# A change to a kernel

A Trainium2 kernel in raw Bass. Each change is traced through the code before it is run; then its result is given, and at the end why.

## The inputs

The reference program's inputs, by name, type and shape:

~~~text
x: float32 [16, 128, 256]
ctx_2048: float32 [16, 128, 256]
g_xattn: float32 [2]
g_ffn: float32 [2]
L0_xattn_time_decay: float32 [256]
L0_xattn_time_first: float32 [256]
L0_ffn_W_q: float32 [256, 128]
L0_ffn_keys: float32 [2, 64, 64]
L0_ffn_down_embed: float32 [512, 256]
L0_ffn_up_embed: float32 [512, 256]
L0_ffn_gate_w: float32 [256, 1024]
L0_ffn_up_w: float32 [256, 1024]
L0_ffn_down_w: float32 [1024, 256]
L1_xattn_Wq: float32 [256, 256]
L1_xattn_Wg: float32 [256, 256]
L1_xattn_bg: float32 [256]
L1_xattn_Wkv: float32 [512, 256]
L1_xattn_Wo: float32 [256, 256]
L1_ffn_expert_bias: float32 [8]
L1_ffn_gate_w: float32 [8, 256]
L1_ffn_w1: float32 [8, 128, 256]
L1_ffn_w2: float32 [8, 256, 128]
L1_ffn_w3: float32 [8, 128, 256]
L1_ffn_sw1: float32 [128, 256]
L1_ffn_sw2: float32 [256, 128]
L1_ffn_sw3: float32 [128, 256]
~~~

## The kernel

This version passes the check below. Parts that the changes do not touch are left out, as marked.

~~~python
from contextlib import ExitStack
import concourse.bass as bass
from concourse import mybir
ALU = mybir.AluOpType
ACT = mybir.ActivationFunctionType
F32 = mybir.dt.float32
F32R = mybir.dt.float32r
BF16 = mybir.dt.bfloat16
U32 = mybir.dt.uint32
AX_X = mybir.AxisListType.X
P = 128
NSEQ = 16
D = 256
C = D // P
GT = 4
GN = GT * P
NG = NSEQ // GT
NK = 64
TOPK = 8
NEXP = 512
EC = NEXP // P
HEADS = 16
HD = D // HEADS
HC = HEADS // C
KVW = P + HC
IC = 1024 // P
NE = 8
LN_EPS = 1e-5
Z_EPS = 1e-6
U_MOST = 60.0
LOWEST = -3.0e38
BANKS = 6
FIRST_MAINS = 3
GROUPS = [range(FIRST_MAINS), range(FIRST_MAINS, NG)]
TILES = NG * GT
def most_blocks(tiles):
    return (2 * P * tiles + NE * (P - 1)) // P
GROUP_BLOCKS = [most_blocks(len(mains) * GT) for mains in GROUPS]
GROUP_PAIRS = [(n + 1) // 2 for n in GROUP_BLOCKS]
PAIRS = sum(GROUP_PAIRS)
SENDS = 8
RESULTS = 6
ROW = D + 1
OUT_ROWS = 2 * P * TILES
LATER = KVW + TOPK * TOPK + C + (2 + C) * NE + TOPK + C * P + 4 * NK + NE * GT + GT + max(GROUP_BLOCKS) + P + 2 * TILES
PAD = P + 1
MAIN_FIRST = [0, 4, 8, 12]
WKV_FIRST = [0, 8, 4, 12]
MLP_UNITS = IC + EC
LAG = 3
RING = LAG + 1
UP = 2 * D
PEER_UP = D
UPS = IC * UP + EC * PEER_UP
def block_cols(w):
    return PEER_UP if w >= IC else UP
def block_at(w):
    return min(w, IC) * UP + max(w - IC, 0) * PEER_UP
def group_of(main):
    return 0 if main < FIRST_MAINS else 1
def pair_of(n):
    return (0, n) if n < GROUP_PAIRS[0] else (1, n - GROUP_PAIRS[0])
def pair_blocks(n):
    grp, i = pair_of(n)
    return min(2, GROUP_BLOCKS[grp] - 2 * i)
def steps(text):
    out = []
    for item in text.split(","):
        kind, g, *which = item.split()
        out += [(kind, int(g), int(part)) for part in which]
    return out
START = """wkv_in 0 0, setup 0 0, wkv_in 0 1, wkv_in 1 0, wkv_in 0 2, split 0 0, wkv_out 0 0, wkv_in 1 1, wkv_out 0 1, wkv_in 1 2,
    wkv_out 0 2 3, split 0 1, kv 0 0, wkv_out 0 4 5, kv 0 1, wkv_out 1 0, wkv_out 0 6 7, x_stats 0 0, wkv_out 1 1, mlp_in 0 0 1,
    wkv_out 1 2, mlp_in 0 2, wkv_out 1 3 4"""
PLAN = {
    ("mlp", 0): {
        1: "wkv_out 1 5, casts 0 0",
        2: "wkv_out 1 6 7, x_stats 1 0, kv 0 2",
        3: "route_in 0 1, kv 0 3, route_in 0 2, kv 0 4, route 0 0, wkv_in 2 0",
        4: "route 0 1, wkv_in 2 1, route 0 2 3, wkv_in 2 2",
        5: "route 0 4 5 6",
        6: "route 0 7 8, wkv_out 2 0",
        7: "wkv_out 2 1",
        8: "peer_in 0 0, wkv_out 2 2 3",
        9: "wkv_out 2 4 5, kv 1 0",
        10: "wkv_out 2 6 7, x_stats 2 0, kv 1 1",
        11: "mlp_in 1 0, kv 1 2",
        12: "mlp_in 1 1",
        13: "mlp 0 14 15, mlp_in 1 2, route_in 1 1 2",
    },
    ("mlp", 1): {
        1: "mlp_out 0 0, kv 1 3 4, route 1 0, kv 2 0",
        2: "route 1 1 2 3, kv 2 1",
        3: "route 1 4, wkv_in 3 0, kv 2 2",
        4: "route 1 5, wkv_in 3 1, kv 2 3",
        5: "wkv_in 3 2, route 1 6 7, kv 2 4",
        6: "route 1 8, wkv_out 3 0 1",
        7: "wkv_out 3 2 3",
        8: "peer_in 1 0, wkv_out 3 4 5",
        9: "kv 3 0",
        10: "wkv_out 3 6 7, x_stats 3 0, kv 3 1",
        11: "kv 3 2 3, mlp_in 2 0",
        12: "kv 3 4, clear 0 0, mlp_in 2 1",
        13: "mlp_in 2 2, route_in 2 1, mlp 1 14 15, route_in 2 2, route_in 3 1 2, qg 0 0 1",
    },
    ("mlp", 2): {
        1: "mlp_out 1 0, attn_in 0 0, route 2 0, route 3 0",
        2: "attn_in 0 1, route 2 1 2, route 3 1",
        3: "attn_in 0 2, route 2 3 4",
        4: "attn 0 0 1 2 3, route 2 5",
        5: "attn 0 4 5 6 7, route 2 6",
        6: "attn_in 1 0, attn 0 8, route 2 7 8",
        7: "attn 0 9 10, attn_in 1 1",
        8: "attn_in 1 2, peer_in 2 0, moe_in 0 0",
        9: "attn 1 0 1 2 3, moe_in 0 1, route 3 2",
        10: "attn 1 4 5 6 7, mlp_in 3 0",
        11: "moe_in 0 2, route 3 3",
        12: "moe 0 0 1, attn 1 8, mlp_in 3 1",
        13: "attn 1 9 10, mlp_in 3 2, moe_in 1 0, mlp 2 14 15, moe_in 1 1",
    },
    ("mlp", 3): {
        1: "mlp_out 2 0, attn_in 2 0, moe_in 1 2, route 3 4",
        2: "attn_in 2 1, moe 1 0 1, route 3 5",
        3: "attn_in 2 2, place 0 0 1 2",
# ... lines 125 to 127 left out
        7: "attn 2 9, place 1 0 1 2",
        8: "attn 2 10, peer_in 3 0, moe_in 2 0, rows 1 4 5, send 1 4 5",
        9: "moe_in 2 1, rows 1 6, send 1 6",
        10: "moe_in 2 2, rows 1 7, send 1 7",
        11: "moe 2 0 1, place 2 0 1 2",
        12: "rows 2 8 9 10, send 2 8 9 10",
        13: "mlp 3 14 15, rows 2 11, send 2 11, load 0 0 1 2",
    },
}
LAST = """mlp_out 3 0, attn_in 3 0, shared 0 0 1, shared 1 0, shared 2 0, attn_in 3 1, shared 1 1, shared 2 1,
# ... lines 138 to 142 left out
SCHED = steps(START)
for f in range(NG):
    for part in range(1, MLP_UNITS + 2):
        SCHED.append(("mlp", f, part))
        if f == 0 and 1 <= part <= MLP_UNITS - 2:
            SCHED.append(("split", 0, part + 1))
        if f == NG - 1 and LAG + 2 <= part < LAG + 2 + IC:
            SCHED.append(("expert", 0, part - LAG - 2))
        if part in PLAN[("mlp", f)]:
            SCHED += steps(PLAN[("mlp", f)][part])
SCHED += steps(LAST)
APPLY = {"wkv_in": 1, "route_in": 1, "attn_in": 1, "moe_in": 1, "mlp_in": 0}
TRANSPOSE = {kind: part + 1 for kind, part in APPLY.items()}
DEN_SCALE = {(0, 0): 0, (0, 1): 1, (1, 0): 0, (1, 1): 2}
NORM_ACT = {("wkv_in", 1), ("mlp_in", 0)}
XN_ORDER = {s[:2]: n for n, s in enumerate(s for s in SCHED if APPLY.get(s[0]) == s[2])}
SPLIT_ORDER = {s: n for n, s in enumerate(s for s in XN_ORDER if s[0] == "mlp_in")}
STATS = ("wkv_in", "x_stats", "attn_in", "moe_in")
STATS_ORDER = {s[:2]: n for n, s in enumerate(s for s in SCHED if s[0] in STATS and s[2] == 0)}
XN_COUNT = {s: sum(1 for r, m in XN_ORDER.items() if m <= n and (r in NORM_ACT) == (s in NORM_ACT))
            for s, n in XN_ORDER.items()}
ALL_UNITS = [("mlp", f, u) for f in range(NG) for u in range(MLP_UNITS)]
ROUTE_TURN = {s[1]: n for n, s in enumerate(s for s in SCHED if s[0] == "route" and s[2] == 2)}
HID_TURN = {s: n + 1 for n, s in enumerate(s for s in ALL_UNITS if s[2] >= IC)}
def wkv_seqs(g):
    return [WKV_FIRST[g] + t for t in range(GT)]
def route_seqs(g):
    return [2 * g, 2 * g + 1, 2 * g + 8, 2 * g + 9]
def main_seqs(f):
    return [MAIN_FIRST[f] + t for t in range(GT)]
def build(nc, io):
    with ExitStack() as ctx:
        def sb(name, shape, dt=F32):
            return ctx.enter_context(nc.sbuf_tensor(name, shape, dt))
        def sem(name):
            return ctx.enter_context(nc.semaphore(name))
        ring = [ctx.enter_context(nc.psum_tensor(f"ring{k}", [P, GN], F32)) for k in range(BANKS)]
        acc = [ctx.enter_context(nc.psum_tensor(f"acc{k}", [P, 2, D], F32)) for k in range(2)]
# ... lines 181 to 190 left out
        def const(width):
            at[0] += width
            return later[:, at[0] - width:at[0]]
# ... lines 194 to 209 left out
        with nc.sbuf_tensor("ax_l", [P, C, GN], F32R) as ax_l:
# ... lines 211 to 216 left out
        with nc.sbuf_tensor("qg_h", [P, C, UP], F32R) as qg_h:
# ... lines 218 to 222 left out
        with nc.sbuf_tensor("qg_l", [P, C, UP], F32R) as qg_l:
# ... lines 224 to 264 left out
        with nc.sbuf_tensor("ax_h", [P, C, GN], F32R) as ax_h:
# ... lines 266 to 268 left out
        act_s = [sb(f"act_s{k}", [P, GN]) for k in range(RING)]
        host_s = sb("host_s", [P, 2, GN])
# ... lines 271 to 307 left out
        with nc.sbuf_tensor("up_h", [P, UPS], F32R) as up_h:
            pass
        up_e = sb("up_e", [P, UPS])
        w_down = sb("w_down", [P, MLP_UNITS, D])
        x_rows = [nc.dram_tensor(f"x_rows{grp}", (n * P, ROW), F32, kind="Internal").ap()
                  for grp, n in enumerate(GROUP_BLOCKS)]
        y_rows = nc.dram_tensor("y_rows", (OUT_ROWS, D), F32, kind="Internal").ap()
# ... lines 315 to 322 left out
        x_blocks = [main_b_words[:, k * 2 * ROW:(k + 1) * 2 * ROW].rearrange("p (j d) -> p j d", j=2) for k in range(4)]
        x_block_t = [act_s[k][:, :].rearrange("p (c n) -> p c n", c=C) for k in range(2)]
        y_blocks = [act_s[2], act_s[3], v_t[0], v_t[1]] + [
            kv_sum[:, MAIN_FIRST[g] + 2:MAIN_FIRST[g] + GT, :].rearrange("p b m -> p (b m)")[:, 0:GN] for g in (1, 2)]
        hid_blocks = [rows[:, :, :].rearrange("p r n -> p (r n)") for rows in (pairs, pair_rep)]
# ... lines 328 to 351 left out
        xn_scaled = sem("xn_scaled")
        rstd_made = sem("rstd_made")
        high_ready = sem("high_ready")
        ev_ready = sem("ev_ready")
        first_values = sem("first_values")
        scanned = sem("scanned")
        own_scaled = sem("own_scaled")
        past_added = sem("past_added")
        recip_ready = sem("recip_ready")
        den_scaled = sem("den_scaled")
        den_ready = sem("den_ready")
        y_ready = sem("y_ready")
        k_ready = sem("k_ready")
        diff_ready = sem("diff_ready")
        exp_ready = sem("exp_ready")
        routes_ready = sem("routes_ready")
        exps_high = sem("exps_high")
        hid_ready = sem("hid_ready")
        down_done = sem("down_done")
        acc_free = sem("acc_free")
        gate_ready = sem("gate_ready")
        chosen_ready = sem("chosen_ready")
        shared_ready = sem("shared_ready")
        slots_ready = sem("slots_ready")
        owners_ready = sem("owners_ready")
        rows_scaled = sem("rows_scaled")
        rows_cleared = sem("rows_cleared")
        row_sent = [sem(f"row_sent{k}") for k in range(SENDS)]
        blocks_loaded = [sem(f"blocks_loaded{k}") for k in range(4)]
        home_ready = sem("home_ready")
        block_silu = sem("block_silu")
        y_sent = [sem(f"y_sent{k}") for k in range(RESULTS)]
        y_back = [sem(f"y_back{q}") for q in range(2 * FIRST_MAINS)]
        y_added = sem("y_added")
        tile_back = [sem(f"tile_back{t}") for t in range(GT)]
        zeros_ready = sem("zeros_ready")
        shared_loaded = sem("shared_loaded")
# ... lines 389 to 396 left out
        def block_source(w):
            return io["w_mlp"][w] if w < IC else io["w_peer"][w - IC]
        place = {}
        last_xt_read = {}
        def full(eng, key):
            k, n = place[key]
            eng.wait_ge(bank_full[k], n)
            return ring[k]
        def freed(eng, key):
            k, n = place[key]
            eng.wait_ge(bank_free[k], n)
        def weigh_values(eng, g, c):
            ee_a, v = ee_a_of[g], v_of[g]
            eng.wait_ge(ctx_loaded[g], 16 * C)
            freed(eng, (("wkv_in", g), "T", c))
            va = ee_a[c][:, :, :].rearrange("p s (t j) -> p s t j", t=GT)[:, :, :, 1:]
            return eng.tensor_tensor(va[:, 0], va[:, 1], v[c][:, :].rearrange("p (t j) -> p t j", t=GT), ALU.mult)
        def by_token(words):
            return words.rearrange("p (t j) -> p t j", t=GT)[:, :, 1:]
        def past_of(g, c, s):
            return ee_b_of[g][c][:, s, :].rearrange("p (t j) -> p t j", t=GT)[:, :, 0:P]
        def add_past(eng, g, c, s):
            own = by_token(ee_a_of[g][c][:, s, :])
            return eng.scalar_tensor_tensor(own, own, own_weight[:, c:c + 1], past_of(g, c, s), ALU.mult, ALU.add)
        def last_stats(step, seqs):
            if step in STATS_ORDER:
                return STATS_ORDER[step]
            return max(STATS_ORDER[("x_stats", g)] for g in range(NG) if set(seqs) & set(wkv_seqs(g)))
        def step_seqs(step):
            return (main_seqs(step[1]) if step[0] in ("mlp_in", "attn_in", "moe_in") else
                    route_seqs(step[1]) if step[0] == "route_in" else wkv_seqs(step[1]))
        def shifted(step):
            return any(last_stats(s, step_seqs(s)) == STATS_ORDER[step] or
                       s[0] != "wkv_in" and step[0] == "x_stats" and set(step_seqs(s)) & set(wkv_seqs(step[1]))
                       for s in NORM_ACT)
        def free_sem(key):
            return bank_free[place[key][0]]
        def unit_of(f, u):
            return f * MLP_UNITS + u
        def hidden_made(eng, n):
            kind, f, u = ALL_UNITS[n]
            if ALL_UNITS[n] in HID_TURN:
                eng.wait_ge(hid_ready, HID_TURN[ALL_UNITS[n]])
            else:
                freed(eng, ((kind, f), "B", u))
        def sent(eng, grp):
            for k in range(SENDS):
                done = sum(1 for g in range(GROUPS[grp][-1] + 1) for n in range(2 * GT) if (g * 2 * GT + n) % SENDS == k)
                eng.wait_ge(row_sent[k], 16 * done)
        def y_done(eng, n):
            for k in range(RESULTS):
                blocks = sum(pair_blocks(m) for m in range(k, n, RESULTS))
                if blocks:
                    eng.wait_ge(y_sent[k], 16 * blocks)
        def fetch_tile(eng, t):
            y_done(eng, PAIRS)
            if t >= 2:
                eng.wait_ge(y_added, 1)
            rows = slice(((NG - 1) * GT + t) * 2 * P, ((NG - 1) * GT + t + 1) * 2 * P)
            eng.dma_start(tile_homes[t // 2][:, t % 2, :, :],
                          y_rows[rows].rearrange("(a p) d -> p a d", p=P)).then_inc(tile_back[t], 16)
        def by_seq(words):
            return words.rearrange("p (a j h) -> p a h j", a=2, h=2)
        def halves(words):
            return words.rearrange("p (a h j) -> p a h j", a=2, h=2)
        def load_rows(eng, g, b):
            eng.dma_start(x_nat[:, b:b + 2, :], io["x"][b:b + 2].rearrange("b p d -> p b d")).then_inc(x_loaded[g], 16)
        def xt_wait(eng, n):
            if n > 0:
                k, turn = place[last_xt_read[n - 1]]
                eng.wait_ge(bank_full[k], turn)
# ... lines 468 to 472 left out
        def _(pe):
            uses = [0]
            def open_bank(key):
                k, n = uses[0] % BANKS, uses[0] // BANKS + 1
                uses[0] += 1
                place[key] = (k, n)
                if n > 1:
                    pe.wait_ge(bank_free[k], n - 1)
                return ring[k]
            def close_bank(key, last):
                last.then_inc(bank_full[place[key][0]], 1)
            def transpose_xn(step):
                n = XN_ORDER[step]
                pe.wait_ge(xn_scaled if step in NORM_ACT else xn_ready, XN_COUNT[step])
                for c in range(C):
                    key = (step, "T", c)
                    bank = open_bank(key)
                    for t in range(GT):
                        last = pe.transpose(bank[:, t * P:(t + 1) * P], xn[n % 2][:, t, c * P:(c + 1) * P], ident)
                    close_bank(key, last)
            def three_pass(out, wh, wl, xh, xl, first, final):
                pe.matmul(out, wl, xh, start=first, stop=False, skip_group_check=True)
                pe.matmul(out, wh, xl, start=False, stop=False, skip_group_check=True)
                return pe.matmul(out, wh, xh, start=False, stop=final, skip_group_check=True)
            def block_up(step, name, u, place_of):
                key = (step, name, u)
                bank = open_bank(key)
                first = block_at(u)
                for c in range(C):
                    cols = slice(first + place_of(c) * P, first + (place_of(c) + 1) * P)
                    last = three_pass(bank[:, :], up_h[:, cols], up_l[:, cols], xt_h[:, c, :], xt_l[:, c, :],
                                      c == 0, c == C - 1)
                close_bank(key, last)
                return key
            def down(f, u):
                n = unit_of(f, u)
                if u == 0 and f > 0:
                    pe.wait_ge(acc_free, 2 * f)
                hidden_made(pe, n)
                final = u == MLP_UNITS - 1
                for t in range(GT):
                    tok = slice(t * P, (t + 1) * P)
                    last = pe.matmul(acc[t // 2][:, t % 2, :], act_s[n % RING][:, tok], w_down[:, u, :],
                                     start=u == 0 and t % 2 == 0, stop=final, skip_group_check=True)
                last.then_inc(down_done, 1)
            def shared_down(step, g):
                pe.wait_ge(shared_ready, g + 1)
                for p in range(2):
                    key = (step, "S", p)
                    bank = open_bank(key)
                    for t in range(2):
                        tok = slice((2 * p + t) * P, (2 * p + t + 1) * P)
                        last = pe.matmul(bank[:, t * D:(t + 1) * D], hid_shared[g][:, tok], w_shared_down, start=t == 0,
                                         stop=True, skip_group_check=True)
                    close_bank(key, last)
            def transpose_blocks(n):
                pe.wait_ge(blocks_loaded[n % 4], 16 * (n // 4 + 1))
                key = (("blk", n), "T")
                bank = open_bank(key)
                for c in range(C):
                    for j in range(pair_blocks(n)):
                        last = pe.transpose(bank[:, (c * 2 + j) * P:(c * 2 + j + 1) * P],
                                            x_blocks[n % 4][:, j, c * P:(c + 1) * P], ident)
                close_bank(key, last)
            def block_expert(n, j):
                grp, i = pair_of(n)
                return pe.value_load(block_e[0:1, grp, 2 * i + j:2 * i + j + 1], min_val=0, max_val=NE - 1)
            def block_ups(n, experts):
                freed(pe, (("blk", n), "T"))
                key = (("blk", n), "U")
                bank = open_bank(key)
                for j, e in enumerate(experts):
                    for c in range(C):
                        last = pe.matmul(bank[:, j * 2 * P:(j + 1) * 2 * P], x_block_t[n % 2][:, c, j * P:(j + 1) * P],
                                         up_e[:, bass.ds(e * UP + c * 2 * P, 2 * P)], start=c == 0, stop=c == C - 1)
                close_bank(key, last)
            def transpose_hidden(n):
                freed(pe, (("blk", n), "U"))
                key = (("blk", n), "H")
                bank = open_bank(key)
                for j in range(pair_blocks(n)):
                    last = pe.transpose(bank[:, j * P:(j + 1) * P], hid_blocks[n % 2][:, j * P:(j + 1) * P], ident)
                close_bank(key, last)
            def block_downs(n, experts):
                freed(pe, (("blk", n), "H"))
                key = (("blk", n), "D")
                bank = open_bank(key)
                for j, e in enumerate(experts):
                    last = pe.matmul(bank[:, j * D:(j + 1) * D], hid_block_t[n % 2][:, j * P:(j + 1) * P],
                                     w_down[:, bass.ds(e, 1), :].rearrange("p u d -> p (u d)"), start=True, stop=True)
                close_bank(key, last)
            def spread(step, name, k):
                key = (step, name)
                bank = open_bank(key)
                pe.matmul(bank[:, :], sel_exps[:, k, :], exps_t_l[:, :], start=True, stop=False)
                last = pe.matmul(bank[:, :], sel_exps[:, k, :], exps_t_h[:, :], start=False, stop=True)
                close_bank(key, last)
# ... lines 570 to 572 left out
            def once(name, sem, n):
                if name not in first_use:
                    first_use.add(name)
                    pe.wait_ge(sem, n)
# ... lines 577 to 780 left out
        def _(act):
            def split_high(w):
                first, cols = block_at(w), block_cols(w)
                act.wait_ge(stage_loaded[w % 2], 32 * (w // 2 + 1))
                act.activation(up_h[:, first:first + cols], stage[w % 2][:, 0:cols], ACT.Copy).then_inc(wsplit_h, 1)
            def cast_consts():
                act.wait_ge(later_loaded, 16)
                act.wait_ge(sel_loaded, 48)
                act.activation(key_iota[:, :, :].rearrange("p a b -> p (a b)"), key_iota_f, ACT.Copy)
                act.activation(rank_w[:, :], rank_f, ACT.Copy)
                act.activation(bias_g[:, :], bg_cols, ACT.Copy, scale=0.5)
                act.wait_ge(pool_setup, 1)
                act.activation(identb[:, :], ident, ACT.Copy)
                act.activation(sel_picks[:, :, :].rearrange("k c p -> k (c p)"), sel_picks_f, ACT.Copy)
                act.activation(sel_exps[:, :, :].rearrange("k c p -> k (c p)"), sel_exps_f,
                               ACT.Copy).then_inc(casts_ready, 1)
# ... lines 797 to 805 left out
            for kind, g, part in SCHED:
# ... lines 807 to 872 left out
                elif kind == "route" and part == 4:
                    act.wait_ge(diff_ready, ROUTE_TURN[g] + 1)
                    act.activation(pair_d[:, :, :], pair_d[:, :, :], ACT.Exp)
                    act.activation(exps[:, g, :, 0:TOPK + NK], exps[:, g, :, 0:TOPK + NK], ACT.Exp).then_inc(exp_ready, 1)
                elif kind == "mlp_in" and part == 2:
                    xt_wait(act, SPLIT_ORDER[step])
                    for c in range(C):
                        bank = full(act, (step, "T", c))
                        act.activation(xt_h[:, c, :], bank[:, :], ACT.Copy).then_inc(high_ready, 1)
                elif kind == "qg":
                    act.wait_ge(attn_loaded, 32)
                    full(act, (("kv", NG - 1), "K", GT - 1))
                    act.activation(qg_h[:, part, :], wqg[:, part, :], ACT.Copy).then_inc(qg_high, 1)
                elif kind == "attn_in" and part == 2:
# ... lines 887 to 902 left out
                elif kind == "attn" and part < 4:
# ... lines 904 to 906 left out
                    if g > 0:
                        freed(act, (("attn", g - 1), "T", c))
                    act.activation(gate_t[:, c, :], bank[:, :], ACT.Tanh, bias=bias_g[:, c:c + 1],
                                   scale=0.5).then_inc(free_sem((step, "G", c)), 1)
                elif kind == "moe" and part == 0:
                    bank = full(act, (step, "S"))
                    act.activation(s_e[:, :, :], bank[:, 0:GT * NE].rearrange("p (t e) -> p t e", t=GT), ACT.Exp,
                                   scale=-1.0).then_inc(free_sem((step, "S")), 1)
                elif kind == "peer_in":
                    bank = full(act, (("peer_in", g), "PT"))
                    act.activation(by_seq(picks_t[0:TOPK + NK, :]), halves(bank[0:TOPK + NK, 0:GN // 2].bitcast(BF16)),
                                   ACT.Copy).then_inc(free_sem((("peer_in", g), "PT")), 1)
                    bank = full(act, (("peer_in", g), "ET"))
                    act.activation(by_seq(exps_t_h[0:TOPK + NK + 1, :]), halves(bank[0:TOPK + NK + 1, :]), ACT.Copy).then_inc(exps_high, 1)
                elif kind == "mlp":
                    u = part - 1
                    if u < MLP_UNITS:
                        n = unit_of(g, u)
                        bank = full(act, (step, "A", u))
                        if n >= RING:
                            act.wait_ge(down_done, n - RING + 1)
                        act.activation(act_s[n % RING][:, :], bank[:, :],
                                       ACT.Silu).then_inc(free_sem((step, "A", u)), 1)
                        if u == IC:
                            hidden_made(act, n - 1)
                            bank = full(act, (step, "EY"))
                            act.activation(host_s[:, 0, :], bank[:, :], ACT.Copy).then_inc(free_sem((step, "EY")), 1)
                elif kind == "moe":
                    bank = full(act, (step, "A"))
                    act.activation(hid_shared[g], bank[:, :], ACT.Silu).then_inc(free_sem((step, "A")), 1)
                elif kind == "fetch_tile" and part % 2:
                    fetch_tile(act, part)
                elif kind == "rows":
                    t = part
                    main = t // GT
                    b = main_seqs(main)[t % GT]
                    act.wait_ge(chosen_ready, main + 1)
                    for k in range(2):
                        n = 2 * t + k
                        if n >= SENDS:
                            act.wait_ge(row_sent[n % SENDS], 16 * (n // SENDS))
                        act.activation(to_send[n % SENDS][:, D:].bitcast(U32), home[:, t, k:k + 1], ACT.Copy)
                        act.activation(to_send[n % SENDS][:, 0:D], x_nat[:, b, :], ACT.Identity, bias=row_bias[:, t, k:k + 1],
                                       scale=row_scale[:, t, k:k + 1]).then_inc(rows_scaled, 1)
                elif kind == "blk":
                    n = part
                    if n == 0:
                        act.wait_ge(down_done, NG * MLP_UNITS)
                    if n < PAIRS:
                        key = (("blk", n), "T")
# ... lines 957 to 988 left out
        def _(dve):
            links = [0]
            def link(ins):
                links[0] += 1
                ins.then_inc(dve_link, 1)
                dve.wait_ge(dve_link, links[0])
            def free(key, ins):
                ins.then_inc(free_sem(key), 1)
                freed(dve, key)
            def moments(step, seqs):
                n = STATS_ORDER[step] % 2
                kept = mean_rstd[:, seqs[0]:seqs[0] + GT, :] if step[0] == "x_stats" else mv[:, n, :, :]
                for t, b in enumerate(seqs):
                    last = dve.bn_stats(stats[:, n, t, :], x_nat[:, b, :])
                link(last)
                for t in range(GT):
                    last = dve.bn_aggr(kept[:, t, :], stats[:, n, t, :])
                link(last)
                if shifted(step):
                    dve.tensor_scalar(minus_mean[:, n, :], kept[:, :, 0], -1.0, None, ALU.mult)
                dve.tensor_scalar(var_eps[:, n, :], kept[:, :, 1], LN_EPS, None, ALU.add).then_inc(var_ready, 1)
# ... lines 1010 to 1023 left out
            def residual(out, bank, gate):
                return dve.scalar_tensor_tensor(out, bank, gates[:, gate:gate + 1], out, ALU.mult, ALU.add)
            for kind, g, part in SCHED:
# ... lines 1027 to 1142 left out
                elif kind == "route" and part == 8:
# ... lines 1144 to 1151 left out
                    link(dve.tensor_tensor(r_sum[:, :, :], r_sum[:, :, :], zb, ALU.mult))
                    link(dve.scalar_tensor_tensor(r_sum[:, :, :], ix_f[:, :, :], float(NEXP // NK), r_sum[:, :, :],
                                                  ALU.is_ge, ALU.mult))
                    dve.tensor_reduce(exps[:, g, :, TOPK + NK], r_sum[:, :, :], AX_X, ALU.add).then_inc(routes_ready, 1)
                    dve.wait_ge(routes_ready, ROUTE_TURN[g] + 1)
                elif kind == "attn_in" and part == 2:
                    for c in range(C):
                        dve.wait_ge(attn_high, C * g + c + 1)
                        bank = full(dve, (step, "T", c))
                        dve.tensor_tensor(ax_l[:, c, :], bank[:, :], ax_h[:, c, :].bitcast(F32),
                                          ALU.subtract).then_inc(free_sem((step, "T", c)), 1)
                elif kind == "mlp_in" and part == 2:
                    n = SPLIT_ORDER[step]
                    for c in range(C):
                        dve.wait_ge(high_ready, C * n + c + 1)
                        bank = full(dve, (step, "T", c))
                        dve.tensor_tensor(xt_l[:, c, :], bank[:, :], xt_h[:, c, :].bitcast(F32),
                                          ALU.subtract).then_inc(free_sem((step, "T", c)), 1)
                elif kind == "peer_in":
                    dve.wait_ge(exps_high, g + 1)
                    bank = full(dve, (("peer_in", g), "ET"))
                    dve.tensor_tensor(by_seq(exps_t_l[0:TOPK + NK + 1, :]), halves(bank[0:TOPK + NK + 1, :]),
                                      by_seq(exps_t_h[0:TOPK + NK + 1, :].bitcast(F32)),
                                      ALU.subtract).then_inc(free_sem((("peer_in", g), "ET")), 1)
                elif kind == "mlp" and 1 <= part <= MLP_UNITS:
                    u = part - 1
                    n = unit_of(g, u)
                    s = act_s[n % RING]
                    if u >= IC:
                        if u == IC:
                            freed(dve, (step, "EY"))
                        w = host_s[:, 1, :]
                        if HID_TURN[("mlp", g, u)] > 1:
                            dve.wait_ge(hid_ready, HID_TURN[("mlp", g, u)] - 1)
                        bank = full(dve, (step, "RANK", u))
                        free((step, "RANK", u), dve.scalar_tensor_tensor(w, bank[:, :], float(TOPK), host_s[:, 0, :],
                                                                         ALU.is_gt, ALU.mult))
                        bank = full(dve, (step, ("EX", u)))
                        free((step, ("EX", u)), dve.tensor_tensor(w, w, bank[:, :], ALU.mult))
                        if u == MLP_UNITS - 1:
                            bank = full(dve, (step, "OVER"))
                            free((step, "OVER"), dve.tensor_tensor(w, w, bank[:, :], ALU.add))
                        freed(dve, (step, "A", u))
                        dve.tensor_tensor(s[:, :], s[:, :], w, ALU.mult).then_inc(hid_ready, 1)
                    else:
                        freed(dve, (step, "A", u))
                        bank = full(dve, (step, "B", u))
                        free((step, "B", u), dve.tensor_tensor(s[:, :], bank[:, :], s[:, :], ALU.mult))
                elif kind == "shared" and part == 1:
                    dve.wait_ge(rows_scaled, 2 * GT * (g + 1))
                    for p in range(2):
                        b = main_seqs(g)[2 * p]
                        bank = full(dve, (step, "S", p))
                        free((step, "S", p), residual(x_nat[:, b:b + 2, :].rearrange("p t d -> p (t d)"), bank[:, :], 3))
                elif kind == "mlp_out":
                    dve.wait_ge(down_done, (g + 1) * MLP_UNITS)
                    for p in range(2):
                        b = main_seqs(g)[2 * p]
                        residual(x_nat[:, b:b + 2, :], acc[p][:, :, :], 1).then_inc(acc_free, 1)
                    dve.wait_ge(acc_free, 2 * (g + 1))
                elif kind == "attn" and part < 2:
                    c = part
                    freed(dve, (step, "Q", c))
                    dve.scalar_tensor_tensor(q_f[:, c, :], er_s[:, 0, :], 1.0, er_s[:, 1, :], ALU.min,
                                             ALU.add).then_inc(qf_ready, 1)
                elif kind == "attn" and 4 <= part < 8:
# ... lines 1218 to 1223 left out
                    for c in range(C):
                        last = dve.tensor_tensor(
                            att[:, t, c * P:(c + 1) * P].rearrange("p (h d) -> p h d", h=HC),
                            bank[:, c * KVW:c * KVW + P].rearrange("p (h d) -> p h d", h=HC),
                            z_den[:, c * HC:(c + 1) * HC].unsqueeze(2).broadcast_to([P, HC, HD]), ALU.mult)
                    free((step, "AT", t), last)
                elif kind == "attn" and part == 8:
                    for c in range(C):
                        freed(dve, (step, "G", c))
                        bank = full(dve, (step, "T", c))
                        free((step, "T", c), dve.scalar_tensor_tensor(gated_t[:, c, :], gate_t[:, c, :], 1.0, bank[:, :],
                                                                      ALU.add, ALU.mult))
                elif kind == "attn" and part > 8:
                    p = part - 9
                    bank = full(dve, (step, "O", p))
                    b = main_seqs(g)[2 * p]
                    free((step, "O", p), residual(x_nat[:, b:b + 2, :].rearrange("p t d -> p (t d)"), bank[:, :], 2))
                elif kind == "moe" and part == 0:
                    freed(dve, (step, "S"))
                    link(dve.tensor_scalar(s_b[:, :, :], s_e[:, :, :], 1.0, None, ALU.add))
                    link(dve.reciprocal(s_b[:, :, :], s_b[:, :, :]))
# ... lines 1245 to 1364 left out
        def _(pool):
            def split_low(w):
                first, cols = block_at(w), block_cols(w)
                low = up_l[:, first:first + cols]
                pool.wait_ge(wsplit_h, w + 1)
                pool.tensor_tensor(low, stage[w % 2][:, 0:cols], up_h[:, first:first + cols].bitcast(F32),
                                   ALU.subtract).then_inc(wsplit_l, 1)
            pool.memset(minus_half[:, :], -0.5)
            pool.memset(ones[:, :], 1.0)
            for rows in (exps_t_h, exps_t_l, picks_t):
                pool.memset(rows[:, :] if rows is picks_t else rows[:, :].bitcast(F32), 0.0)
            for k in range(2):
                pool.memset(v_x[k][:, :, P:], 1.0)
# ... lines 1378 to 1384 left out
            for kind, g, part in SCHED:
                step = (kind, g)
                ee_a, ee_b, v = ee_a_of[g], ee_b_of[g], v_of[g]
                if step in STATS_ORDER and part == 0:
                    n = STATS_ORDER[step]
                    pool.wait_ge(var_ready, n + 1)
                    b = WKV_FIRST[g]
                    out = rstd2[:, b:b + GT] if kind == "x_stats" else rstd[:, n % 2, :]
                    for s in NORM_ACT:
                        if s[0] == "wkv_in" and STATS_ORDER[s] == n - 2:
                            pool.wait_ge(xn_scaled, XN_COUNT[s])
                    if shifted(step):
                        moved = shift2[:, b:b + GT] if kind == "x_stats" else shift[:, n % 2, :]
                        pool.tensor_tensor(out, var_eps[:, n % 2, :], minus_half[:, :], ALU.pow).then_inc(rstd_made, 1)
                        made += 1
                        pool.wait_ge(rstd_made, made)
                        pool.tensor_tensor(moved, minus_mean[:, n % 2, :], out, ALU.mult).then_inc(rstd_ready, 1)
                    else:
                        pool.tensor_tensor(out, var_eps[:, n % 2, :], minus_half[:, :], ALU.pow).then_inc(rstd_ready, 1)
                elif kind == "wkv_in" and part == 2:
                    for c in range(g == 0, C):
                        weigh_values(pool, g, c).then_inc(ev_ready, 1)
                elif kind == "wkv_out" and part < 3:
                    for c in range(C):
                        if DEN_SCALE.get((g, c)) == part:
                            den = by_token(ee_a[c][:, 1, :])
                            pool.wait_ge(den_scaled, C * g + c + 1)
                            pool.tensor_tensor(den, den, past_of(g, c, 1), ALU.add).then_inc(den_ready, 1)
                elif kind == "wkv_out" and part in (3, 5):
                    c = part // 2 - 1
                    y = by_token(ee_a[c][:, 0, :])
                    pool.wait_ge(own_scaled, C * g + c + 1)
                    pool.tensor_tensor(y, y, past_of(g, c, 0), ALU.add).then_inc(past_added, 1)
                    pool.wait_ge(past_added, C * g + c + 1)
                    pool.wait_ge(recip_ready, C * g + c + 1)
                    pool.tensor_tensor(y, y, by_token(ee_a[c][:, 1, :]), ALU.mult).then_inc(y_ready, 1)
                elif kind == "split":
                    split_low(part)
                elif kind == "qg":
                    pool.wait_ge(qg_high, part + 1)
                    pool.tensor_tensor(qg_l[:, part, :], wqg[:, part, :], qg_h[:, part, :].bitcast(F32),
                                       ALU.subtract).then_inc(qg_low, 1)
                elif kind == "clear":
                    pool.wait_ge(k_ready, NSEQ)
                    pool.memset(spare_row[:, 0:D], 0.0)
                    pool.iota(spare_row[:, D:].bitcast(U32), [[0, 1]], base=OUT_ROWS,
                              channel_multiplier=1).then_inc(zeros_ready, 1)
                elif kind == "send":
                    t = part
                    pool.wait_ge(slots_ready, g + 1)
                    pool.wait_ge(rows_cleared, 32)
                    for k in range(2):
                        n = 2 * t + k
                        pool.wait_ge(rows_scaled, n + 1)
                        pool.indirect_dma_start(x_rows[group_of(g)], bass.IndirectOffsetOnAxis(ap=slots[:, t, k:k + 1], axis=0),
                                                to_send[n % SENDS], None).then_inc(row_sent[n % SENDS], 16)
                elif kind == "blk" and part >= 3:
                    n = part - 3
                    grp, i = pair_of(n)
                    pool.wait_ge(home_ready, n + 1)
                    freed(pool, (("blk", n), "D"))
                    for j in range(pair_blocks(n)):
                        pool.indirect_dma_start(
# ... lines 1448 to 1451 left out
        def _(sp):
            def load_x(g):
                for p in range(2):
                    b = wkv_seqs(g)[2 * p]
                    load_rows(sp, g, b)
            def load_block(w):
                if w >= MLP_UNITS:
                    return
                if w >= 2:
                    sp.wait_ge(wsplit_l, w - 1)
                cols = block_cols(w)
                sp.dma_start(stage[w % 2][:, 0:cols], block_source(w)[:, 0:cols]).then_inc(stage_loaded[w % 2], 16)
                sp.dma_start(w_down[:, w, :], block_source(w)[:, cols:]).then_inc(stage_loaded[w % 2], 16)
            def load_ctx(g):
                for c in range(C):
                    sp.dma_start(v_of[g][c][:, :], io["ctx_t"][g, :, c, :]).then_inc(ctx_loaded[g], 16)
            def load_pair(n):
                if n >= PAIRS:
                    return
                grp, i = pair_of(n)
                sent(sp, grp)
                if n >= 4:
                    full(sp, (("blk", n - 4), "T"))
                    sp.wait_ge(home_ready, n - 3)
                wide = pair_blocks(n)
                sp.dma_start(x_blocks[n % 4][:, 0:wide, :],
                             x_rows[grp][i * 2 * P:(i * 2 + wide) * P].rearrange("(j p) d -> p j d", p=P)).then_inc(
                    blocks_loaded[n % 4], 16)
# ... lines 1480 to 1492 left out
            for kind, g, part in SCHED:
                step = (kind, g)
                if step == ("kv", 0) and part == GT:
                    sp.wait_ge(first_values, 1)
                    sp.wait_ge(ev_ready, C - 1)
                    full(sp, (step, "K", GT - 1))
                    load_ctx(2)
                elif step == ("kv", 1) and part == GT:
                    sp.wait_ge(ev_ready, C * 2 - 1)
                    full(sp, (step, "K", GT - 1))
# ... lines 1503 to 1507 left out
                elif kind == "clear":
                    sp.wait_ge(zeros_ready, 1)
                    for grp, n in enumerate(GROUP_BLOCKS):
                        sp.dma_start(x_rows[grp].rearrange("(n p) d -> p n d", p=P),
                                     spare_row.unsqueeze(1).broadcast_to([P, n, ROW])).then_inc(rows_cleared, 16)
                    sp.wait_ge(wsplit_l, MLP_UNITS)
                    sp.dma_start(stage[0][:, :], io["w_moe"][0][:, 0:UP]).then_inc(shared_loaded, 16)
                    sp.dma_start(w_shared_down, io["w_moe"][0][:, UP:]).then_inc(shared_loaded, 16)
                elif kind == "expert":
                    e = part
                    sp.wait_ge(down_done, unit_of(NG - 1, e) + 1)
                    sp.dma_start(up_e[:, e * UP:(e + 1) * UP], io["w_moe"][1 + e][:, 0:UP]).then_inc(experts_loaded, 16)
                    sp.dma_start(w_down[:, e, :], io["w_moe"][1 + e][:, UP:]).then_inc(experts_loaded, 16)
# ... lines 1521 to 1544 left out
def kernel(**inputs):
# ... lines 1546 to 1549 left out
    def chunked(w):
        return np.ascontiguousarray(w.reshape(-1, P, w.shape[-1]).transpose(1, 0, 2))
    def blocks(ups, down):
        up = np.stack(ups).reshape(len(ups), C, P, -1, P).transpose(3, 2, 1, 0, 4)
        return np.concatenate([up.reshape(-1, P, C * len(ups) * P), down.reshape(-1, P, D)], 2)
    def everywhere(v):
        return np.ascontiguousarray(np.broadcast_to(v, (P,) + v.shape))
# ... lines 1557 to 1576 left out
    arrays = {
# ... lines 1578 to 1582 left out
        "later": np.concatenate([
# ... lines 1584 to 1586 left out
            everywhere(np.tile(np.minimum(np.arange(GT, dtype=f32), 1), NE)),
# ... lines 1588 to 1603 left out
    for name, v in arrays.items():
        v = np.ascontiguousarray(v)
        feeds[f"in_{name}"] = v
        io[name] = nc.dram_tensor(f"in_{name}", v.shape, mybir.dt.from_np(v.dtype), kind="ExternalInput").ap()
    io["out"] = nc.dram_tensor("out_x", (NSEQ, P, D), F32, kind="ExternalOutput").ap()
# ... lines 1609 to 1612 left out
~~~

## The check

Each version is built for the chip and then run in the instruction-level simulator with its race detector on. The run must end, and the outputs must be finite and agree with the reference within bounds. A version can fail by a data race, a semaphore race, a deadlock, NaN or inf, wrong values, a read of memory that it has not written, or a refusal by the build. The simulator fills memory that was never written with NaN and refuses most reads of bytes that still belong to an earlier tile.

## Change 1, to the kernel above

~~~diff
--- before.py
+++ after.py
@@ -79,25 +79,23 @@
         3: "route_in 0 1, kv 0 3, route_in 0 2, kv 0 4, route 0 0, wkv_in 2 0",
         4: "route 0 1, wkv_in 2 1, route 0 2 3, wkv_in 2 2",
         5: "route 0 4 5 6",
-        6: "route 0 7 8, wkv_out 2 0",
-        7: "wkv_out 2 1",
-        8: "peer_in 0 0, wkv_out 2 2 3",
-        9: "wkv_out 2 4 5, kv 1 0",
-        10: "wkv_out 2 6 7, x_stats 2 0, kv 1 1",
-        11: "mlp_in 1 0, kv 1 2",
-        12: "mlp_in 1 1",
+        6: "route 0 7 8",
+        8: "peer_in 0 0, wkv_out 2 0 1",
+        9: "kv 1 0, wkv_out 2 2 3",
+        10: "kv 1 1, wkv_out 2 4 5",
+        11: "kv 1 2, wkv_out 2 6 7, x_stats 2 0, mlp_in 1 0",
+        12: "mlp_in 1 1, kv 1 3 4",
         13: "mlp 0 14 15, mlp_in 1 2, route_in 1 1 2",
     },
     ("mlp", 1): {
-        1: "mlp_out 0 0, kv 1 3 4, route 1 0, kv 2 0",
+        1: "mlp_out 0 0, route 1 0, kv 2 0",
         2: "route 1 1 2 3, kv 2 1",
         3: "route 1 4, wkv_in 3 0, kv 2 2",
         4: "route 1 5, wkv_in 3 1, kv 2 3",
         5: "wkv_in 3 2, route 1 6 7, kv 2 4",
         6: "route 1 8, wkv_out 3 0 1",
-        7: "wkv_out 3 2 3",
-        8: "peer_in 1 0, wkv_out 3 4 5",
-        9: "kv 3 0",
+        8: "peer_in 1 0, wkv_out 3 2 3",
+        9: "kv 3 0, wkv_out 3 4 5",
         10: "wkv_out 3 6 7, x_stats 3 0, kv 3 1",
         11: "kv 3 2 3, mlp_in 2 0",
         12: "kv 3 4, clear 0 0, mlp_in 2 1",
@@ -367,6 +365,7 @@
         routes_ready = sem("routes_ready")
         exps_high = sem("exps_high")
         hid_ready = sem("hid_ready")
+        values_scaled = sem("values_scaled")
         down_done = sem("down_done")
         acc_free = sem("acc_free")
         gate_ready = sem("gate_ready")
@@ -1183,12 +1182,21 @@
                         w = host_s[:, 1, :]
                         if HID_TURN[("mlp", g, u)] > 1:
                             dve.wait_ge(hid_ready, HID_TURN[("mlp", g, u)] - 1)
-                        bank = full(dve, (step, "RANK", u))
-                        free((step, "RANK", u), dve.scalar_tensor_tensor(w, bank[:, :], float(TOPK), host_s[:, 0, :],
-                                                                         ALU.is_gt, ALU.mult))
-                        bank = full(dve, (step, ("EX", u)))
-                        free((step, ("EX", u)), dve.tensor_tensor(w, w, bank[:, :], ALU.mult))
-                        if u == MLP_UNITS - 1:
+                        if u < MLP_UNITS - 1:
+                            dve.wait_ge(values_scaled, (MLP_UNITS - 1 - IC) * g + u - IC + 1)
+                            bank = full(dve, (step, "RANK", u))
+                            free((step, "RANK", u), dve.scalar_tensor_tensor(s[:, :], bank[:, :], float(TOPK), s[:, :],
+                                                                             ALU.is_gt, ALU.mult))
+                            bank = full(dve, (step, ("EX", u)))
+                            free((step, ("EX", u)), dve.tensor_tensor(s[:, :], s[:, :], bank[:, :], ALU.mult))
+                            dve.sem_inc(hid_ready, 1)
+                            continue
+                        else:
+                            bank = full(dve, (step, "RANK", u))
+                            free((step, "RANK", u), dve.scalar_tensor_tensor(w, bank[:, :], float(TOPK), host_s[:, 0, :],
+                                                                             ALU.is_gt, ALU.mult))
+                            bank = full(dve, (step, ("EX", u)))
+                            free((step, ("EX", u)), dve.tensor_tensor(w, w, bank[:, :], ALU.mult))
                             bank = full(dve, (step, "OVER"))
                             free((step, "OVER"), dve.tensor_tensor(w, w, bank[:, :], ALU.add))
                         freed(dve, (step, "A", u))
@@ -1418,6 +1426,11 @@
                     pool.wait_ge(past_added, C * g + c + 1)
                     pool.wait_ge(recip_ready, C * g + c + 1)
                     pool.tensor_tensor(y, y, by_token(ee_a[c][:, 1, :]), ALU.mult).then_inc(y_ready, 1)
+                elif kind == "mlp" and IC <= part - 1 < MLP_UNITS - 1:
+                    s = act_s[unit_of(g, part - 1) % RING]
+                    freed(pool, (step, "EY"))
+                    freed(pool, (step, "A", part - 1))
+                    pool.tensor_tensor(s[:, :], s[:, :], host_s[:, 0, :], ALU.mult).then_inc(values_scaled, 1)
                 elif kind == "split":
                     split_low(part)
                 elif kind == "qg":
~~~

### Trace

1. Hunks in order.
 - PLAN f=0: wkv_out 2 0..7 move from parts 6-10 to 8-11, x_stats 2 to part 11, and kv 1 3 4 from f=1 part 1 to f=0 part 12.
 - PLAN f=1: wkv_out 3 2 3 move from part 7 to 8, and 4 5 from part 8 to 9 after kv 3 0.
 - New semaphore `values_scaled`.
 - DVE mlp: units 8..10 work in place on `act_s`, wait for `values_scaled`, and increment `hid_ready` with `dve.sem_inc`, then `continue`. Unit 11 keeps the old path through `host_s[:, 1, :]`.
 - Pool mlp: units 8..10 multiply `act_s` by `host_s[:, 0, :]`.

2. Constants. IC = 8, EC = 4, MLP_UNITS = 12, RING = 4. Pool's condition `IC <= part - 1 < MLP_UNITS - 1` takes u = 8, 9, 10. DVE's `u < MLP_UNITS - 1` inside `u >= IC` takes the same three. Pool increments three times per main. DVE waits `(MLP_UNITS - 1 - IC) * g + u - IC + 1`: g=0 gives 1, 2, 3; g=1 gives 4, 5, 6; g=3 ends at 12. The counts match exactly, and Pool alone increments.

3. Values. Before: s * ((rank > 8) * host * EX). After: Pool makes s * host, then DVE makes (rank > 8) * that, then times EX. The product has the same factors in another order, so only fp32 rounding moves. Unit 11 still adds OVER to w before the multiply, which is why it stays on the old path.

4. Does Pool read finished data? ACT writes `act_s[n % RING]` with Silu and increments `free_sem((step, "A", u))`; Pool has `freed(pool, (step, "A", part - 1))`. ACT writes `host_s[:, 0, :]` and increments the EY bank's semaphore; Pool has `freed(pool, (step, "EY"))`. Both keys are in `place`, because the PE function stands first and other engines already use them. Both increments sit on the producing ACT instructions, so they mark completion. Operands are F32 in SBUF, and Pool touches no PSUM, as the Trainium skill's PSUM page demands of GpSimd.

5. Does DVE read `act_s` without waiting for ACT, now that `freed(dve, (step, "A", u))` is skipped? `values_scaled` rises when Pool's instruction completes, and that instruction waited for A. The chain ACT, Pool, DVE is closed by `dve.wait_ge(values_scaled, ...)`.

6. Is `hid_ready` raised too early by `dve.sem_inc`? It rides on no engine instruction, and the Trainium skill's PSUM page warns that a sequencer increment may fire while an earlier engine instruction is in flight. Here the line before is `free((step, ("EX", u)), ...)`, whose body runs `ins.then_inc(free_sem(key), 1)` and then `freed(dve, key)`. DVE's sequencer therefore waits for the EX multiply's completion before it reaches `sem_inc`. The wait also counts properly: PE reopens a bank only after `bank_free[k] >= n - 1`, so value n for this key needs this key's own increment. The RANK result is likewise waited for before EX reads s.

7. `hid_ready` as a count: `HID_TURN` numbers units 8..11 of f=0 as 1..4, then 5..8, and so on. Each DVE branch adds one, and each unit after the first waits for `HID_TURN - 1`. For u=11 of f=0 it waits for 3, raised by three `sem_inc`; its own `then_inc` makes 4. PE's down(8) waits for 1. The increments are serialized on DVE.

8. Reuse of buffers. ACT overwrites slot n % 4 only after `down_done >= n - 3`, and the down of unit n-4 followed `hid_ready`, which followed Pool and DVE. For `host_s[:, 0, :]` in main f+1, ACT runs `hidden_made(act, n - 1)`, which is B 7 freed by DVE. DVE reached B 7 of f+1 after waiting for all three `values_scaled` of main f, and its own u=11 read precedes it with waits. Pool's reads are thus finished before ACT rewrites. In the mlp steps `host_s[:, 1, :]` belongs to DVE alone.

9. Can Pool's new waits close a cycle with the splits? For f=0, SCHED puts split part+1 after each mlp part. At part 9 Pool waits for A 8, whose low half came from split 8 after part 7. At part 10 it waits for A 9, and split 9 ran after part 8. At part 11 it waits for A 10, and split 10 ran after part 9. Split 11 follows part 10, in time for A 11. SP's load of w=11 needs `wsplit_l >= 10`, met by split 9. No unit waits for a split behind its own Pool step.

10. Does A u wait for something behind Pool? ACT needs `down_done >= n - 3`: for u=8 that is 5, units 0..4; for u=10 it is 7, units 0..6. These have B-type or earlier hidden values, none of them a unit Pool has yet to scale. RANK and EX banks are now freed later, after A's Silu as well as EY. The PE order of A, RANK and EX in a part is left out; with six banks a jam would require A u to open six or more banks after RANK u, which no printed line suggests.

11. DVE now waits for Pool in parts 9-11, so Pool's earlier items must not need later DVE work. In f=0, wkv_out 2 2 3 stands in part 9: Pool waits there for `own_scaled` 5 and `recip_ready` 5. If DVE made that reciprocal only in wkv_out 4, behind mlp part 10, a cycle would form. The DVE lines for wkv_out are left out, so this cannot be closed from print. The move places 2 3, 4 5 and 6 7 in separate parts, and Pool's steps 3 and 5 come at the end of a pair, which agrees with producers at or before those steps. DEN_SCALE has no key for g=2 or 3, so Pool's parts 0..2 do nothing there.

12. The other Pool items between the mlp steps. x_stats 2 in part 11 waits for `var_ready`, made by DVE at the same step. `clear` in f=1 part 12 waits for k_ready 16, and kv 3 4 stands just before it. In f=3, send waits for slots, rows_cleared and rows_scaled; the printed place and rows steps for g=1 and g=2 come earlier, while lines 125 to 127 are left out.

13. Moved data. mlp_in 1 takes sequences 4..7, which are wkv_seqs(2); x_stats 2 still precedes mlp_in 1 0 in part 11. The orders of XN_ORDER and STATS_ORDER are computed from SCHED, and the relative order of those steps is unchanged. kv 1 3 4 stay before kv 2 0, and SP's load at kv 1 part 4 waits for `ev_ready` 3, raised long before by wkv_in 1. Interleaving kv with wkv_out occurs already in START. The scratch that kv and wkv_out might share is in lines left out.

14. `continue` leaves the DVE loop body early. The branch is an `elif`, so only code after the whole chain could be lost; that region is partly left out and nothing printed points to any.

15. Weighing. The riskiest new access is DVE's in-place read of `act_s` after Pool, closed by the wait for `values_scaled`; the riskiest increment, `dve.sem_inc`, is closed by `freed(dve, key)` inside `free`. What remains is a deadlock between Pool's wkv_out waits and DVE in unprinted lines, possible but not supported by the printed ones. The forecast is a pass.

Verdict before the run: it passes the check (chance of passing: 77 in 100).

### Result

The version passed the check. It also gave the right result on a Trainium2 chip.

## Why change 1 passed

A near version failed with a data race:

~~~text
RaceCondition: Single-core race (core 0)
READ(host_s) without proper synchronization with prior op WRITE(host_s) which is Activation instruction #76, but this READ is only synchronized with Activation instructions through #75.
Prior Instruction I-3728 : ACT Activation wait:S[bank_full1]>=8 out=[dt.float32@host_s_set:[[1024, 128], [1, 512]]] in=[dt.float32@ring1_set:[[512, 128], [1, 512]], 0, 1, 0] func=ActivationFunctionType.Copy  update:S[bank_free1]++1
[cut]
~~~

From that version to this one:

~~~diff
--- before.py
+++ after.py
@@ -366,5 +366,4 @@
         exps_high = sem("exps_high")
         hid_ready = sem("hid_ready")
-        y_picked = sem("y_picked")
         values_scaled = sem("values_scaled")
         down_done = sem("down_done")
@@ -932,5 +931,4 @@
                             bank = full(act, (step, "EY"))
                             act.activation(host_s[:, 0, :], bank[:, :], ACT.Copy).then_inc(free_sem((step, "EY")), 1)
-                            act.sem_inc(y_picked, 1)
                 elif kind == "moe":
                     bank = full(act, (step, "A"))
@@ -1431,5 +1429,5 @@
                 elif kind == "mlp" and IC <= part - 1 < MLP_UNITS - 1:
                     s = act_s[unit_of(g, part - 1) % RING]
-                    pool.wait_ge(y_picked, g + 1)
+                    freed(pool, (step, "EY"))
                     freed(pool, (step, "A", part - 1))
                     pool.tensor_tensor(s[:, :], s[:, :], host_s[:, 0, :], ALU.mult).then_inc(values_scaled, 1)
~~~

The new access most easily broken is Pool's read of `host_s[:, 0, :]`, which ACT's Copy of the EY bank fills just before. The line that holds it is `freed(pool, (step, "EY"))`: the semaphore it waits on is raised by the Copy itself, through `.then_inc(free_sem((step, "EY")), 1)`, so it rises when the Copy completes.

The near version waited for `y_picked`, raised by a separate `act.sem_inc(y_picked, 1)` after the Copy. The message says that a READ of `host_s` was ordered only through ACT #75, while the Copy (`update:S[bank_free1]++1`) is #76. The reader is likely Pool's multiply. Instruction #75 is likely the unit 8 Silu, which stands just before the Copy and is covered by `freed(pool, (step, "A", part - 1))`. So `y_picked` added no ordering with the Copy.

The rule comes from the Trainium skill's PSUM page, and the message agrees with it: an increment on a sequencer instruction shows dispatch of earlier work, not completion. The change's own `dve.sem_inc(hid_ready, 1)` stays sound because `free` runs `freed(dve, key)` first, so the EX multiply has finished. No run of the near version on a chip is shown.

The trace in hindsight. Step 4 decided it: it saw that the EY increment sits on the producing ACT instruction and that Pool waits for it with `freed(pool, (step, "EY"))`, and that wait is exactly what the near version lacked. Step 6 applied the same rule to `dve.sem_inc` and found the wait inside `free`. Step 15 ranked the `act_s` read as riskiest; the near run's race was on `host_s`, already closed in step 4.

The counts hold: `values_scaled` 1 to 12, `own_scaled` 5, `ev_ready` 3, `wsplit_l` 10.



Steps 10, 11, 13 and 14 rested partly on left-out lines: PE's bank order, DVE's `wkv_out` work, shared scratch, and the loop's end. The pass settles the deadlock doubts of 10 and 11 for this build, and the checked run found no fault from 13 or 14.

To carry over. When a change adds a reader on another engine, check that its wait is met by an increment attached to the producing instruction or, where that is a compute instruction, to a later compute instruction of the same engine, or by an increment of another engine that had itself waited for such a one; a separate `sem_inc` after the producing instruction is sound only if that engine first waits for the producer's completion or drains.
